# A change to a kernel

A Trainium2 kernel in Tile for eight cores. Each change is traced through the code before it is run; then its result is given, and at the end why.

## The inputs

From the reference program:

~~~python
kernel_name = 'mk_xattn_seq_d1_seqx_r4_e59146'
~~~

The reference program's inputs, by name, type and shape, before any split over the cores:

~~~text
x: bfloat16 [8, 512, 256]
ctx_1024: bfloat16 [8, 1601, 256]
L0_xattn_Wq: bfloat16 [256, 256]
L0_xattn_bq: bfloat16 [256]
L0_xattn_Wk: bfloat16 [256, 256]
L0_xattn_bk: bfloat16 [256]
L0_xattn_Wv: bfloat16 [256, 256]
L0_xattn_bv: bfloat16 [256]
L0_xattn_Wo: bfloat16 [256, 256]
L0_xattn_bo: bfloat16 [256]
L0_xattn_ln_g: bfloat16 [256]
L0_xattn_ln_b: bfloat16 [256]
~~~

## The kernel

This version passes the check below.

~~~python
from concourse import mybir
from concourse.libnrt import PhysicalAddress, logical_to_physical_core_id
from concourse.masks import make_identity
from concourse.kernels.custom_comms.operand import get_peer_info
BF = mybir.dt.bfloat16
F32 = mybir.dt.float32
U32 = mybir.dt.uint32
ALU = mybir.AluOpType
ACTF = mybir.ActivationFunctionType
ET = mybir.EngineType
N = 512
D = 256
S = 1601
KT = 13
TAIL = S - 12 * 128
SPLITS = [(0, 2), (2, 1), (3, 1)]
def input_shard_spec():
    b = ("core_a", "core_b", "hbm")
    return {"x": (b, None, None), "ctx_1024": (b, None, None)}
def kernel(tc, ins, outs):
    nc = tc.nc
    out = outs[0]
    x, ctx = ins["x"], ins["ctx_1024"]
    W = {k: ins["L0_xattn_" + k] for k in ("Wq", "bq", "Wk", "bk", "Wv", "bv", "Wo", "bo", "ln_g", "ln_b")}
    with (
        tc.sbuf_pool(name="const", bufs=1) as cp,
        tc.sbuf_pool(name="ptile", bufs=24) as pp,
        tc.sbuf_pool(name="work", bufs=3) as wp,
        tc.psum_pool(name="ps", bufs=3) as sps,
        tc.psum_pool(name="pa", bufs=1) as aps,
        tc.psum_pool(name="pm", bufs=1) as mps,
    ):
        every = cp.tile([128, 8, 4, D], BF, name="every")
        with tc.collective(replica_groups=[list(range(8))], shared_outs=[every[:]], sems=len(SPLITS)) as cc:
            body(tc, nc, cc, out, x, ctx, W, every, cp, pp, wp, sps, aps, mps)
def body(tc, nc, cc, out, x, ctx, W, every, cp, pp, wp, sps, aps, mps):
    x_sb = cp.tile([128, 4, D], BF, name="x_sb")
    c_sb = cp.tile([128, KT, D], BF, name="c_sb")
    wq_sb = cp.tile([128, 2, D], BF, name="wq_sb")
    wk_sb = cp.tile([128, 2, D], BF, name="wk_sb")
    wv_sb = cp.tile([128, 2, D], BF, name="wv_sb")
    brow = cp.tile([1, 2, 16, 32], BF, name="brow")
    bv_b = cp.tile([128, D], BF, name="bv_b")
    g_b = cp.tile([128, D], BF, name="g_b")
    b_b = cp.tile([128, D], BF, name="b_b")
    wo_p = cp.tile([128, 4, D], BF, name="wo_p")
    xs = x[0].rearrange("(p t) d -> p t d", t=4)
    cmain = ctx[0][0:1536, :].rearrange("(p t) d -> p t d", t=12)
    zb = cp.tile([128, 512], BF, name="zb")
    nc.vector.memset(brow[:, 0].rearrange("p h d -> p (h d)").bitcast(U32), 0)
    nc.vector.memset(brow[:, 1].rearrange("p h d -> p (h d)").bitcast(U32), 0x3F803F80)
    nc.vector.memset(zb[:, 0:256].bitcast(U32), 0)
    nc.gpsimd.dma_start(out=brow[:, 0, :, 0:16], in_=W["bq"][:].rearrange("(o h d) -> o h d", o=1, d=16))
    nc.gpsimd.dma_start(out=brow[:, 1, :, 0:16], in_=W["bk"][:].rearrange("(o h d) -> o h d", o=1, d=16))
    nc.sync.dma_start(out=x_sb[:, 0:2], in_=xs[:, 0:2])
    nc.scalar.dma_start(out=wq_sb[:], in_=W["Wq"][:, :].rearrange("(k p) n -> p k n", p=128))
    nc.sync.dma_start(out=c_sb[:, 0:2], in_=cmain[:, 0:2])
    nc.scalar.dma_start(out=wk_sb[:], in_=W["Wk"][:, :].rearrange("(k p) n -> p k n", p=128))
    nc.sync.dma_start(out=c_sb[:, 2:4], in_=cmain[:, 2:4])
    nc.sync.dma_start(out=c_sb[:, 4:8], in_=cmain[:, 4:8])
    nc.sync.dma_start(out=c_sb[:, 8:12], in_=cmain[:, 8:12])
    nc.sync.dma_start(out=c_sb[0:TAIL, 12], in_=ctx[0][1536:S, :])
    nc.sync.dma_start(out=x_sb[:, 2:4], in_=xs[:, 2:4])
    nc.sync.dma_start(out=wv_sb[:], in_=W["Wv"][:, :].rearrange("(k p) n -> p k n", p=128))
    nc.sync.dma_start(out=bv_b[:], in_=W["bv"][:].partition_broadcast(128))
    ident = cp.tile([128, 128], BF, name="ident")
    make_identity(nc, ident[:])
    wqp = cp.tile([128, 2, 16, 32], BF, name="wqp")
    wkp = cp.tile([128, 2, 16, 32], BF, name="wkp")
    warm = cp.tile([128, 8], F32, name="warm")
    nc.vector.memset(warm[:], 0.0)
    nc.scalar.activation(warm[:], warm[:], ACTF.Exp)
    nc.vector.memset(wqp[:].rearrange("p k h d -> p (k h d)").bitcast(U32), 0)
    nc.vector.memset(wkp[:].rearrange("p k h d -> p (k h d)").bitcast(U32), 0)
    v_p = cp.tile([128, KT, 16, 32], BF, name="v_p")
    nc.vector.memset(zb[:, 256:512].bitcast(U32), 0)
    for t in range(0, 12, 4):
        nc.gpsimd.memset(v_p[:, t:t + 4, :, 16:32], 1.0)
    nc.gpsimd.memset(v_p[:, 12, :, 16:32], 1.0)
    nc.gpsimd.memset(wo_p[:], 0.0)
    mhalf = cp.tile([128, 4], F32, name="mhalf")
    nc.gpsimd.memset(mhalf[:], -0.5)
    wsrc = W["Wo"][:, :].rearrange("(g j d) n -> j d g n", j=4, d=16)
    for j in range(4):
        nc.sync.dma_start(out=wo_p[32 * j:32 * j + 16], in_=wsrc[j])
    nc.sync.dma_start(out=wo_p[16:17, 0, :], in_=W["bo"][:].unsqueeze(0))
    nc.sync.dma_start(out=g_b[:], in_=W["ln_g"][:].partition_broadcast(128))
    nc.sync.dma_start(out=b_b[:], in_=W["ln_b"][:].partition_broadcast(128))
    def wpad(dst, src, h0, h1):
        nc.vector.tensor_copy(dst[:, :, h0:h1, 0:16], src[:].rearrange("p k (h d) -> p k h d", d=16)[:, :, h0:h1])
    xT = cp.tile([128, 2, 4, 128], BF, name="xT")
    QT = cp.tile([128, 4, 512], BF, name="QT")
    KTt = cp.tile([128, 4, KT * 128], BF, name="KTt")
    cT = cp.tile([128, 2, KT, 128], BF, name="cT")
    bias_f = cp.tile([128, 2, 4], F32, name="bias_f")
    def bank(shape, dt=F32, early=False):
        if early == "acc":
            flat = acc_t[:].rearrange("p a b -> p (a b)")
            if dt == BF:
                flat = flat.bitcast(BF)
            n = 1
            for d in shape[1:]:
                n *= d
            flat = flat[:, 0:n]
            if len(shape) == 2:
                return flat
            if len(shape) == 3:
                return flat.rearrange("p (a b) -> p a b", a=shape[1])
            return flat.rearrange("p (a b c) -> p a b c", a=shape[1], b=shape[2])
        if early:
            return sps.tile(shape, dt, name="s", tag="s", padded_shape=None)
        return mps.tile(shape, dt, name="m", tag="m")
    def bias_cols():
        ps = bank([128, 2, 4])
        for i in range(2):
            for g in range(4):
                nc.tensor.matmul(ps[:, i, g:g + 1], lhsT=brow[0:1, i, 4 * g:4 * g + 4, :], rhs=ident[0:1, 0:1], start=True, stop=True)
        nc.vector.tensor_copy(bias_f[:], ps[:])
    def x_transpose(t0, nt, early=False):
        ps = bank([128, 2, nt, 128], BF, early)
        for k in range(2):
            for t in range(nt):
                nc.tensor.transpose(ps[:, k, t, :], x_sb[:, t0 + t, 128 * k:128 * k + 128], ident[:])
        nc.vector.tensor_copy(xT[:, :, t0:t0 + nt], ps[:])
    def q_proj(g, t0, nt, early=False):
        ps = bank([128, nt * 128], F32, early)
        for k in range(2):
            nc.tensor.matmul(ps[:], lhsT=wqp[:, k, 4 * g:4 * g + 4, :], rhs=xT[:, k, t0:t0 + nt], start=(k == 0), stop=(k == 1))
        nc.vector.tensor_scalar(QT[:, g, t0 * 128:(t0 + nt) * 128], ps[:], bias_f[:, 0, g:g + 1], 0.25, op0=ALU.add, op1=ALU.mult)
    def c_transpose(t0, nt, early=False, eng="dve"):
        ps = bank([128, 2, nt, 128], BF, early)
        for k in range(2):
            for t in range(nt):
                rows = TAIL if t0 + t == 12 else 128
                nc.tensor.transpose(ps[:, k, t, 0:rows], c_sb[0:rows, t0 + t, 128 * k:128 * k + 128], ident[0:rows, 0:rows])
        w = TAIL if t0 == 12 else 128
        if eng == "act":
            nc.scalar.copy(cT[:, :, t0:t0 + nt, 0:w], ps[:, :, :, 0:w])
        else:
            nc.vector.tensor_copy(cT[:, :, t0:t0 + nt, 0:w], ps[:, :, :, 0:w])
    def k_proj(g, t0, nt, early=False, eng="dve"):
        cols = (nt - 1) * 128 + (TAIL if t0 + nt == KT else 128)
        ps = bank([128, cols], F32, early)
        for k in range(2):
            nc.tensor.matmul(ps[:], lhsT=wkp[:, k, 4 * g:4 * g + 4, :],
                             rhs=cT[:, k].rearrange("p t c -> p (t c)")[:, t0 * 128:t0 * 128 + cols], start=(k == 0), stop=(k == 1))
        dst = KTt[:, g, t0 * 128:t0 * 128 + cols]
        if eng == "act":
            nc.scalar.activation(dst, ps[:], ACTF.Identity, bias=bias_f[:, 1, g:g + 1])
        else:
            nc.vector.tensor_scalar(dst, ps[:], bias_f[:, 1, g:g + 1], None, op0=ALU.add)
    def v_proj(t0, nt, early=False):
        ps = bank([128, nt, D], F32, early)
        rows = TAIL if t0 == 12 else 128
        for t in range(nt):
            for k in range(2):
                nc.tensor.matmul(ps[0:rows, t], lhsT=cT[:, k, t0 + t, 0:rows], rhs=wv_sb[:, k], start=(k == 0), stop=(k == 1))
        for t in range(nt):
            nc.vector.tensor_tensor(v_p[0:rows, t0 + t, :, 0:16], ps[0:rows, t].rearrange("p (h d) -> p h d", d=16),
                                    bv_b[0:rows].rearrange("p (h d) -> p h d", d=16), op=ALU.add)
    def dummy(n, k=1):
        ps = mps.tile([128, 512], F32, name="m", tag="m")
        for _ in range(k):
            nc.tensor.matmul(ps[0:32, 0:n], lhsT=zb[:, 0:32], rhs=zb[:, 0:n], start=True, stop=True)
    def warm_pe(n, k):
        for _ in range(k):
            nc.tensor.matmul(acc_t[0:32].rearrange("p a b -> p (a b)")[:, 0:n], lhsT=zb[:, 0:32], rhs=zb[:, 0:n], start=True, stop=True)
    acc_t = aps.tile([128, 2, 256], F32, name="acc")
    sched = tc.manual_schedule(engines={ET.PE, ET.Activation})
    sched.__enter__()
    warm_pe(256, 14)
    wpad(wqp, wq_sb, 0, 4)
    wpad(wkp, wk_sb, 0, 4)
    x_transpose(0, 2, early=True)
    warm_pe(256, 2)
    c_transpose(0, 2, early=True)
    bias_cols()
    q_proj(0, 0, 2, early=True)
    warm_pe(256, 1)
    k_proj(0, 0, 2, early=True, eng="act")
    warm_pe(256, 1)
    c_transpose(2, 2)
    warm_pe(256, 1)
    def rest_pads():
        wpad(wqp, wq_sb, 4, 16)
        wpad(wkp, wk_sb, 4, 16)
    done = {("q", 0), ("k", 0, 0), ("k", 0, 1), ("k", 0, 2), ("k", 0, 3)}
    def T(f, *a):
        return (f, a)
    def run_task(t):
        f, a = t
        f(*a)
        if f is q_proj and a[1] == 0:
            done.add(("q", a[0]))
        if f is k_proj:
            for i in range(a[2]):
                done.add(("k", a[0], a[1] + i))
        if f is v_proj:
            for i in range(a[1]):
                done.add(("v", a[0] + i))
    A = "acc"
    plan = {
        0: [T(k_proj, 0, 2, 2), T(c_transpose, 4, 4, A)],
        1: [T(k_proj, 0, 4, 4), T(c_transpose, 8, 4, A)],
        2: [T(k_proj, 0, 8, 4), T(c_transpose, 12, 1, A)],
        3: [T(k_proj, 0, 12, 1), T(v_proj, 0, 2, A), T(x_transpose, 2, 2)],
        4: [T(v_proj, 2, 2, A), T(rest_pads), T(q_proj, 1, 0, 4)],
        5: [T(v_proj, 4, 2), T(k_proj, 1, 0, 4)],
        6: [T(v_proj, 6, 2), T(k_proj, 1, 4, 4)],
        7: [T(v_proj, 8, 2), T(k_proj, 1, 8, 4)],
        8: [T(v_proj, 10, 2), T(k_proj, 1, 12, 1)],
        9: [T(v_proj, 12, 1)],
        10: [T(q_proj, 2, 0, 4)], 12: [T(k_proj, 2, 0, 4)], 14: [T(k_proj, 2, 4, 4)], 16: [T(k_proj, 2, 8, 4)], 17: [T(k_proj, 2, 12, 1)],
        18: [T(q_proj, 3, 0, 4)], 19: [T(k_proj, 3, 0, 4)], 21: [T(k_proj, 3, 4, 4)], 23: [T(k_proj, 3, 8, 4)], 25: [T(k_proj, 3, 12, 1)],
        26: [T(q_proj, 0, 2, 2)],
    }
    FILL = 1024
    attnT = cp.tile([128, 4, 512], BF, name="attnT")
    def score(g, q0, w, kt0, nk, hp):
        rows = TAIL if kt0 == 12 else 128
        ps = sps.tile([128, 2, 512], F32, name="s", tag="s")
        p = pp.tile([128, 2, nk, w], BF, name=f"p{nk}", tag="p")
        for i in range(nk):
            for hh in range(2):
                j = 2 * hp + hh
                k0 = (kt0 + i) * 128
                nc.tensor.matmul(ps[0:rows, hh, i * w:(i + 1) * w], lhsT=KTt[32 * j:32 * j + 32, g, k0:k0 + rows],
                                 rhs=QT[32 * j:32 * j + 32, g, q0:q0 + w], start=True, stop=True, tile_position=(32 * j, 0))
        nc.scalar.activation(p[0:rows].rearrange("p h k w -> p h (k w)"), ps[0:rows, :, 0:nk * w], ACTF.Exp)
        return p
    nacc = [0]
    def av(g, acc, kt0, i, ptiles):
        rows = TAIL if kt0 == 12 else 128
        for j in range(4):
            nc.tensor.matmul(acc[32 * j:32 * j + 32], lhsT=v_p[0:rows, kt0 + i, 4 * g + j, :],
                             rhs=ptiles[j // 2][0:rows, j % 2, i], start=(kt0 + i == 0), stop=(kt0 + i == 12), tile_position=(0, 32 * j))
    def finish(g, acc, q0, w):
        den = wp.tile([128, 256], F32, name="den", tag="den")
        num = wp.tile([128, 256], F32, name="num", tag="num")
        nc.vector.stream_shuffle(den[:, 0:w], acc, [16] * 32)
        nc.vector.tensor_copy(num[:, 0:w], acc)
        rec = wp.tile([128, 256], F32, name="rec", tag="rec")
        nc.vector.reciprocal(rec[:, 0:w], den[:, 0:w])
        nc.vector.tensor_tensor(attnT[:, g, q0:q0 + w], num[:, 0:w], rec[:, 0:w], op=ALU.mult)
    def ep_head(s, t0, nt, last):
        o = mps.tile([128, 2, D], F32, name="m", tag="m")
        for t in range(nt):
            nc.tensor.matmul(o[:, t], lhsT=ident[:], rhs=x_sb[:, t0 + t], start=True, stop=False)
            for g in range(3 if last else 4):
                nc.tensor.matmul(o[:, t], lhsT=attnT[:, g, (t0 + t) * 128:(t0 + t + 1) * 128], rhs=wo_p[:, g], start=False, stop=(g == 3))
        return o
    def ep_tail(s, t0, nt, o, last):
        st = wp.tile([128, 2, 6], F32, name="st", tag="st")
        mv = wp.tile([128, 2, 2], F32, name="mv", tag="mv")
        rs = wp.tile([128, 2], F32, name="rs", tag="rs")
        ve = wp.tile([128, 2], F32, name="ve", tag="ve")
        for t in range(nt):
            if last:
                nc.tensor.matmul(o[:, t], lhsT=attnT[:, 3, (t0 + t) * 128:(t0 + t + 1) * 128], rhs=wo_p[:, 3], start=False, stop=True)
            nc.vector.bn_stats(st[:, t], o[:, t])
            nc.vector.bn_aggr(mv[:, t], st[:, t])
        nc.vector.tensor_scalar(ve[:, 0:nt], mv[:, 0:nt, 1], 1e-5, None, op0=ALU.add)
        nc.gpsimd.tensor_tensor(rs[:, 0:nt], ve[:, 0:nt], mhalf[:, 0:nt], op=ALU.pow)
        us = []
        for t in range(nt):
            u = wp.tile([128, D], F32, name="u", tag="u")
            nc.vector.scalar_tensor_tensor(u[:], o[:, t], mv[:, t, 0:1], g_b[:], op0=ALU.subtract, op1=ALU.mult)
            us.append(u)
        for t in range(nt):
            nc.vector.scalar_tensor_tensor(every[:, 0, t0 + t], us[t][:], rs[:, t:t + 1], b_b[:], op0=ALU.mult, op1=ALU.add)
    def epilogue(s, t0, nt):
        ep_tail(s, t0, nt, ep_head(s, t0, nt, False), False)
    orow = out[:, :, :].rearrange("b (p t) d -> p b t d", t=4)
    def ship(s, t0, nt):
        tl = slice(t0, t0 + nt)
        for arm in tc.SwitchCoreId([ET.Pool, ET.SP], n=128):
            rank = arm.logical % 8
            base = arm.logical - rank
            if rank:
                peer = get_peer_info(arm.pa, _pa(arm, base))
                cc.remote_dma(every[:, rank, tl], every[:, 0, tl], remote_sem=cc.sems[s], pid=peer.peer_pid,
                              routing_id=peer.peer_routing_id, dma_engine_mask=peer.peer_dma_mask)
            else:
                if s == 0:
                    cc.wait_entry_barrier(synchronizes=[every[:]])
                inc = 0
                for r in range(1, 8):
                    inc += get_peer_info(_pa(arm, base + r), arm.pa).peer_dma_mask.bit_count()
                cc.wait_inc(cc.sems[s], inc, acquire=[every[:]])
                for t in range(t0, t0 + nt):
                    nc.sync.dma_start(out=orow[:, :, t], in_=every[:, :, t])
    LAG = 2
    HALF = 950
    units = []
    for s, (t0, nt) in enumerate(SPLITS):
        w = nt * 128
        step = 512 // w
        for g in range(4):
            for kt0 in list(range(0, 12, step)) + [12]:
                units.append((s, t0 * 128, w, g, kt0, 1 if kt0 == 12 else step))
    pend = []
    accs = {}
    ships = []
    def pop_kt():
        (s, q0, w, g, kt0, nk), pt, i = pend[0]
        if kt0 + i == 0:
            accs[g] = acc_t[:, nacc[0] % 2, 0:w]
            nacc[0] += 1
        av(g, accs[g], kt0, i, pt)
        if kt0 == 12:
            finish(g, accs[g], q0, w)
            if g == 3 and s < len(SPLITS) - 1:
                ships.append([3, s])
        pend[0][2] += 1
        if i + 1 == nk:
            pend.pop(0)
        return w
    def cols(t):
        f, a = t
        if f is c_transpose or f is x_transpose:
            return 256 * a[1]
        if f is q_proj or f is k_proj:
            return 256 * a[2]
        if f is v_proj:
            return 512 * a[1]
        return 0
    hold = 0
    for n, u in enumerate(units):
        s, q0, w, g, kt0, nk = u
        assert ("q", g) in done and ("k", g, kt0 + nk - 1) in done, u
        pend.append([u, [score(g, q0, w, kt0, nk, hp) for hp in range(2)], 0])
        fill = FILL if s == 0 else 0
        for t in plan.get(n, []):
            fill -= cols(t)
            run_task(t)
        for e in ships:
            e[0] -= 1
        if ships and ships[0][0] <= 0:
            e = ships.pop(0)[1]
            epilogue(e, *SPLITS[e])
            ship(e, *SPLITS[e])
        if n > 9 and fill > 100:
            dummy(min(512, fill), max(1, fill // 512))
        if hold:
            hold -= 1
            continue
        for _ in range(2):
            if len(pend) > LAG and n >= 5:
                kt, nk = pend[0][0][4], pend[0][0][5]
                if all(("v", kt + k) in done for k in range(nk)):
                    for _ in range(nk):
                        pop_kt()
                    if kt == 12:
                        hold = 1
                        break
    last = len(SPLITS) - 1
    while pend[0][0][4] != 12:
        pop_kt()
    o = ep_head(last, *SPLITS[last], True)
    pop_kt()
    ep_tail(last, *SPLITS[last], o, True)
    sched.__exit__(None, None, None)
    ship(last, *SPLITS[last])
def _pa(arm, logical):
    return PhysicalAddress.from_phys(logical_to_physical_core_id(logical, arm.node_id_4), node_id=arm.node_id_4)
~~~

## The check

Each version is built for the chip and then run in the instruction-level simulator with its race detector on. The run must end, and the outputs must be finite and agree with the reference within bounds. A version can fail by a data race, a semaphore race, a deadlock, NaN or inf, wrong values, a read of memory that it has not written, or a refusal by the build. The simulator fills memory that was never written with NaN and refuses most reads of bytes that still belong to an earlier tile. Tile gives a tile its slot at its first write; tiles of one tag take their slots in the order in which the code first writes them, while other ready work may be reordered; a deadlock over slots is found when the kernel is built. The race detector takes semaphore waits and drains, with what follows from them, as order. Queue order serves between TensorE's matmuls and transposes, except in the row-tile case below; on another engine it does not order a compute instruction's write after an earlier compute instruction's read, whatever the distance. It also counts as data races, when nothing orders them, two engines on one PSUM bank and 32-partition quadrant, reads included; two matmuls from different row tiles of one tiling mode into one bank and quadrant; and two Pool instructions in which different Q7 cores both read or both write the same 16 partitions, the cores being counted from each operand's start partition. A wait on an engine's compute instruction covers its earlier compute instructions. Most reads of SBUF or PSUM bytes last written under another tensor's name are refused, padding included.

## Change 1, to the kernel above

~~~diff
--- before.py
+++ after.py
@@ -24,7 +24,7 @@
     W = {k: ins["L0_xattn_" + k] for k in ("Wq", "bq", "Wk", "bk", "Wv", "bv", "Wo", "bo", "ln_g", "ln_b")}
     with (
         tc.sbuf_pool(name="const", bufs=1) as cp,
-        tc.sbuf_pool(name="ptile", bufs=24) as pp,
+        tc.sbuf_pool(name="ptile", bufs=32) as pp,
         tc.sbuf_pool(name="work", bufs=3) as wp,
         tc.psum_pool(name="ps", bufs=3) as sps,
         tc.psum_pool(name="pa", bufs=1) as aps,
@@ -205,14 +205,11 @@
         2: [T(k_proj, 0, 8, 4), T(c_transpose, 12, 1, A)],
         3: [T(k_proj, 0, 12, 1), T(v_proj, 0, 2, A), T(x_transpose, 2, 2)],
         4: [T(v_proj, 2, 2, A), T(rest_pads), T(q_proj, 1, 0, 4)],
-        5: [T(v_proj, 4, 2), T(k_proj, 1, 0, 4)],
-        6: [T(v_proj, 6, 2), T(k_proj, 1, 4, 4)],
-        7: [T(v_proj, 8, 2), T(k_proj, 1, 8, 4)],
-        8: [T(v_proj, 10, 2), T(k_proj, 1, 12, 1)],
-        9: [T(v_proj, 12, 1)],
-        10: [T(q_proj, 2, 0, 4)], 12: [T(k_proj, 2, 0, 4)], 14: [T(k_proj, 2, 4, 4)], 16: [T(k_proj, 2, 8, 4)], 17: [T(k_proj, 2, 12, 1)],
-        18: [T(q_proj, 3, 0, 4)], 19: [T(k_proj, 3, 0, 4)], 21: [T(k_proj, 3, 4, 4)], 23: [T(k_proj, 3, 8, 4)], 25: [T(k_proj, 3, 12, 1)],
-        26: [T(q_proj, 0, 2, 2)],
+        5: [T(k_proj, 1, 0, 4)], 6: [T(v_proj, 4, 2)], 7: [T(k_proj, 1, 4, 4)], 8: [T(v_proj, 6, 2)],
+        9: [T(k_proj, 1, 8, 4)], 10: [T(v_proj, 8, 2)], 11: [T(v_proj, 10, 2), T(k_proj, 1, 12, 1)], 12: [T(q_proj, 2, 0, 4)],
+        13: [T(k_proj, 2, 0, 4)], 14: [T(v_proj, 12, 1)], 15: [T(k_proj, 2, 4, 4)], 17: [T(k_proj, 2, 8, 4)],
+        19: [T(k_proj, 2, 12, 1), T(q_proj, 3, 0, 4)], 20: [T(k_proj, 3, 0, 4)], 22: [T(k_proj, 3, 4, 4)], 24: [T(k_proj, 3, 8, 4)],
+        26: [T(k_proj, 3, 12, 1)], 27: [T(q_proj, 0, 2, 2)],
     }
     FILL = 1024
     attnT = cp.tile([128, 4, 512], BF, name="attnT")
@@ -329,9 +326,8 @@
         s, q0, w, g, kt0, nk = u
         assert ("q", g) in done and ("k", g, kt0 + nk - 1) in done, u
         pend.append([u, [score(g, q0, w, kt0, nk, hp) for hp in range(2)], 0])
-        fill = FILL if s == 0 else 0
+        work = sum(cols(t) for t in plan.get(n, []))
         for t in plan.get(n, []):
-            fill -= cols(t)
             run_task(t)
         for e in ships:
             e[0] -= 1
@@ -339,20 +335,26 @@
             e = ships.pop(0)[1]
             epilogue(e, *SPLITS[e])
             ship(e, *SPLITS[e])
-        if n > 9 and fill > 100:
-            dummy(min(512, fill), max(1, fill // 512))
+            work += 1024
+        pops = min(2, (1700 - work) // 512) if kt0 < 12 else 0
         if hold:
             hold -= 1
-            continue
-        for _ in range(2):
-            if len(pend) > LAG and n >= 5:
-                kt, nk = pend[0][0][4], pend[0][0][5]
-                if all(("v", kt + k) in done for k in range(nk)):
-                    for _ in range(nk):
-                        pop_kt()
-                    if kt == 12:
-                        hold = 1
-                        break
+            pops = 0
+        navs = 0
+        while pops > 0 and n >= 5 and len(pend) > LAG:
+            kt, nk = pend[0][0][4], pend[0][0][5]
+            if not all(("v", kt + k) in done for k in range(nk)):
+                break
+            for _ in range(nk):
+                pop_kt()
+            navs += 1
+            pops -= 1
+            if kt == 12:
+                hold = 1
+                break
+        fill = 1350 - work - 512 * navs
+        if s == 0 and n > 9 and fill >= 128:
+            dummy(min(512, fill), max(1, fill // 512))
     last = len(SPLITS) - 1
     while pend[0][0][4] != 12:
         pop_kt()
~~~

### Trace

1. The diff, hunk by hunk.
 - `bufs=24` becomes `bufs=32` for pool `ptile`, tag `p`.
 - `plan` is redealt: the v_proj, k_proj and q_proj tasks move to other unit numbers; tags `m` and `s` and scratch `acc_t` are unchanged.
 - `fill -= cols(t)` becomes a sum `work`, taken before the tasks run.
 - The pop loop now takes `pops = min(2, (1700 - work) // 512) if kt0 < 12 else 0`, an epilogue adds 1024 to `work`, and the dummies move after the pops. This touches `pend`, `hold`, `acc_t` and tag `m`.
 - The closing drain, `while pend[0][0][4] != 12`, is untouched.

2. Space. A `p` slot is at most [128,2,2,256] bf16, 2048 bytes per partition, so 32 slots take 64 KiB, 16 KiB more than before. The const tiles come to about 84 KiB (`every` 16, `v_p` and `KTt` 13 each, the rest small) and `work` to about 12 KiB. The total is near 160 KiB against about 208 KiB usable. This closes.

3. Units. With s=0, w=256 and step 2, each g has kt0 = 0,2,...,10,12: 7 units, n=0..27. With s=1 and s=2, w=128 and step 4: kt0 = 0,4,8,12, so 4 units per g, n=28..43 and n=44..59.

4. Do the redealt projections still precede their scores (the assert)? For g=1, unit 7 needs k 0,1 (plan 5), unit 9 needs 4,5 (plan 7), unit 11 needs 8,9 (plan 9), unit 13 needs 12 (plan 11). For g=2, q is in plan 12 and k in 13, 15, 17, 19 for units 14, 16, 18, 20. For g=3, q is in 19 and k in 20, 22, 24, 26 for units 21, 23, 25, 27. `q_proj(0, 2, 2)` in plan 27 precedes unit 28. The assert holds everywhere.

5. Are V tiles ready for each av? The line `if not all(("v", kt + k) in done ...)` breaks before any pop whose V is missing. The final drain has no such test, but `v_proj(12, 1)` runs at plan 14, long before it. This closes.

6. Can `pend` outgrow 32 slots, that is 16 units, and block the fixed PE and Activation order? Lengths after each unit:
 - n=0..4: 5.
 - n=5, work 1024, one pop (unit 0): 5. n=6 is kt0=12: 6.
 - n=7..10, work 1024, one pop each (units 1..4): 6. n=11, work 1280, none: 7. n=12 pops unit 5: 7. n=13: 8.
 - n=14, work 512, two allowed; unit 6 has kt 12, so `hold = 1` and break: 8. n=15 held: 9.
 - n=16 pops 7,8: 8. n=17 pops 9: 8. n=18 pops 10,11: 7. n=19: 8. n=20: 9. n=21 pops 12,13, hold: 8. n=22: 9.
 - n=23 pops 14,15; n=24 pops 16; n=25 pops 17,18: 7. n=26 pops 19,20, hold: 6. n=27: 7.
 The peak just after an append is 10 units, 20 tiles. Slots suffice, so no slot cycle arises here.

7. Accumulators. Groups are still popped one after another, alternating halves of `acc_t` by `nacc[0] % 2`. The start flag of a new group clears bits only after the previous group's last matmul has been issued; the Trainium skill's PSUM page says clearing touches bits, not data, so the finished half stays readable. The DVE reads of that bank are ordered against PE by Tile. No fault is found.

8. The s=1 and s=2 trips.
 - n=28 pops 21,22: 6. n=29 pops 23,24: 5. n=30 pops 25,26: 4. n=31 is kt0=12: 5.
 - n=32 pops 27 (kt 12, hold; `ships` gets [3,0]): 5. n=33 held: 6. n=34 pops 28,29: 5.
 - n=35: the epilogue for s=0 runs; kt0=12, no pop: 6.
 - n=36 pops 30,31, hold: 5. n=37 held: 6. n=38 pops 32,33: 5. n=39: 6.
 From here the cycle repeats: each four units gain four and lose four, because one unit is held and the kt0=12 unit pops nothing.

9. The last trips. n=48 pops 42,43 (ships [3,1]); n=51 runs its epilogue; n=52 pops 46,47; n=54 pops 48,49; n=56 pops 50,51 and sets hold; n=57 is held; n=58 pops 52,53; n=59 is kt0=12 and pops nothing. What remains is units 54..59: six units, not the tail of one group.

10. Does the drain suit six units? Unit 54 is s=2, g=2, kt0=8. `while pend[0][0][4] != 12: pop_kt()` pops its four k tiles and stops at unit 55, kt0=12 of g=2. So `ep_head(last, ..., True)` runs with `for g in range(3 if last else 4)` and reads `attnT[:, 2, 384:512]`, but `finish` for g=2 at q0=384 has not been traced.
 The single `pop_kt()` after it then finishes g=2, and `ep_tail` reads `attnT[:, 3, 384:512]`.

11. Who writes those bytes? Only `finish` writes `attnT`, at `[:, g, q0:q0 + w]`. For g=3, s=0 wrote columns 0:256 and s=1 wrote 256:384. Columns 384:512 of g=3 belong to units 56..59, which are never popped, so nothing in the program ever writes them. The tile is alone under its tag in a `bufs=1` pool. The PE matmuls therefore read never-written SBUF, on every schedule, and `o[:, t]` for the last split is spoiled.

12. Before the change pops also ran on kt0=12 units, so up to six units per four could be drained and `pend` stayed near LAG; the drain reached g=3's kt 12. That agrees with a passing kernel.

13. Weighing. Slots, space, V order and accumulators hold. The certain fault is the early end of the drain: unwritten `attnT` columns are read by the PE in the last split. The read itself comes first; the NaN it carries into `o` and `every` would be the next symptom, so an unwritten read is forecast, with NaN as the close alternative.

Verdict before the run: it reads memory that it has not written, or goes out of bounds (chance of passing: 3 in 100).

### Result

The version read memory that it had not written, or went out of bounds.

~~~text
concourse.bass_interp.WorkerFailure: Worker process crashed during simulation: 3 (exit code 1), 5 (exit code 1), 8 (exit code 1)
Worker 3 raised RuntimeError: Attempt to read data for sbuf tensor attnT_236 (id: 29) accessed memory that's uninitialized
(The other workers' errors are in this exception's `raised`, and on stderr.)
~~~

## Trying a fix

Steps 10 and 11 found it: `attnT_236`, refused as uninitialized in worker 3, is `attnT`, whose g=3 columns 384:512 units 56..59 never supply. The untouched drain condition must run to the last unit; repairing it there keeps the new pop pacing.

~~~diff
--- before.py
+++ after.py
@@ -357,5 +357,5 @@
             dummy(min(512, fill), max(1, fill // 512))
     last = len(SPLITS) - 1
-    while pend[0][0][4] != 12:
+    while len(pend) > 1:
         pop_kt()
     o = ep_head(last, *SPLITS[last], True)
~~~

Units 54..58 drain in 17 calls, tracing `finish` for g=2 before `ep_head`; the single `pop_kt()` then takes unit 59, tracing `finish` for g=3 before `ep_tail`. No slots are added: the peak stays 20 `p` tiles of 32. The drain now crosses a group boundary, but `nacc` still alternates halves and no ship entry arises at s=2. What remains is a race hidden by the early crash, which seems unlikely. Chance of passing: 90 in 100.

The patched version passed the check.

The run confirms that the longer drain ends the refusal, and that no race lay behind it; the patched version was not run on a chip. The patch cures the fault and gives up no part of the change. The 17 drain calls recount. The cause names the g=3 columns alone, but the g=2 slice of step 10 is read first. The `if kt0 < 12 else 0` limit is another place, at the price of the new pacing.

## Why change 1 failed

A stop condition that tests a unit's kind rather than its place suits only a queue already down to the last group. In the first passing kernel pops also ran on kt0=12 units, so the loop began with units 58 and 59 alone, where the stop is right.

On a chip the last split would be wrong too (not run): the code never writes g=3 of `attnT` for the last 128 columns.

The trace in hindsight. The forecast was right. Steps 8 to 11 decided it, and their recount holds: units 54 to 59 are left, the loop stops at unit 55, and the g=2 read comes before the g=3 one. Step 2 is off: "about 84 KiB" of const tiles recounts to about 81 KiB, and the space conclusion stands. The peak of 10 units and 20 tiles in step 6 recounts the same. The patched version passed with slots, V order and accumulator handling unchanged, which bears out those steps.

To carry over. When a change alters how fast a software-pipelined queue is drained, count what is left after the last trip and check that the closing loop's stop condition still names the last group rather than an earlier one.
